# A change to a kernel

A Trainium2 kernel in Tile. Each change is traced through the code before it is run; then its result is given, and at the end why.

## The inputs

The reference program's inputs, by name, type and shape:

~~~text
x: float32 [8, 256, 512]
fside_S2_0: float32 [256]
ctx_2048: float32 [8, 256, 512]
mask_BxSx4224_bf0: bool [8, 256, 1056]
L0_attn_Wq: float32 [512, 512]
L0_attn_Wk: float32 [128, 512]
L0_attn_Wv: float32 [128, 512]
L0_attn_Wo: float32 [512, 512]
L0_attn_lambda_q1: float32 [16]
L0_attn_lambda_k1: float32 [16]
L0_attn_lambda_q2: float32 [16]
L0_attn_lambda_k2: float32 [16]
L0_attn_ln_w: float32 [32]
L0_xattn_k: float32 [32, 512]
L0_ffn_gate_up_proj: float32 [8, 704, 512]
L0_ffn_down_proj: float32 [8, 512, 352]
L0_ffn_router_w: float32 [8, 512]
L1_attn_w_qkv: float32 [1536, 512]
L1_attn_w_o: float32 [512, 512]
L1_xattn_wq: float32 [512, 512]
L1_xattn_wk: float32 [512, 512]
L1_xattn_wv: float32 [512, 512]
L1_xattn_wo: float32 [512, 512]
L1_ffn_W_gate: float32 [16, 512]
L1_ffn_W_qkv: float32 [1536, 512]
~~~

## The kernel

This version passes the check below. Parts that the changes do not touch are left out, as marked.

~~~python
# ... lines 1 to 4 stand in the diff
from concourse import mybir
from concourse._compat import with_exitstack
from concourse.masks import make_identity
F32 = mybir.dt.float32
BF16 = mybir.dt.bfloat16
AF = mybir.ActivationFunctionType
ALU = mybir.AluOpType
AX = mybir.AxisListType
PSUM = bass.MemoryType.PSUM
P = 128
B, S, D = 8, 256, 512
NT = B * S // P
TPG = 4
NG = NT // TPG
GT = TPG * P
KB = D // P
EPS = 1e-5
FAR = 1.0e30
H0, HD0 = 16, 16
LAMBDA_INIT = 0.8 - 0.6 * math.exp(-0.3 * 12)
H1, HD1 = 16, 32
NHEAD = 8
NH = S // NHEAD
E, FF = 8, 352
FCH = [(0, 128), (128, 128), (256, 96)]
KPAD = 128 + D
NB = 2 * B * S // P + E - 1
NS = 2 * B * S // P + E // 2
# ... lines 33 to 38 stand in the diff
    xin = a["x"].rearrange("b s d -> (b s) d").rearrange("(t p) d -> p t d", p=P)
    cin = a["ctx_2048"].rearrange("b s d -> (b s) d").rearrange("(t p) d -> p t d", p=P)
    xout = out.rearrange("b s d -> (b s) d").rearrange("(t p) d -> p t d", p=P)
    const = ctx.enter_context(tc.tile_pool(name="const", bufs=1))
    small = ctx.enter_context(tc.tile_pool(name="small", bufs=4))
    def x_tiles(pool):
        return [pool.tile([P, D], F32, tag=f"x{t}", name=f"x{t}") for t in range(NT)]
    rt = ctx.enter_context(tc.tile_pool(name="m_rt", bufs=1))
    x = []
    x_first = ExitStack()
    x.extend(x_tiles(x_first.enter_context(tc.tile_pool(name="xa", bufs=1))))
# ... lines 50 to 53 left out
    ident = const.tile([P, P], F32, tag="ident", name="ident")
    make_identity(nc, ident)
    ident_b = const.tile([P, P], BF16, tag="ident_b", name="ident_b")
    nc.vector.tensor_copy(ident_b, ident)
    pick = const.tile([P, 32], F32, tag="pick", name="pick")
    nc.vector.tensor_reduce(pick, ident.rearrange("p (s j) -> p j s", s=4), AX.X, ALU.add)
    ones_v = const.tile([P, 32], F32, tag="ones_v", name="ones_v")
    nc.gpsimd.memset(ones_v, 1.0)
    neg_half = const.tile([P, H1], F32, tag="neg_half", name="neg_half")
    nc.gpsimd.memset(neg_half, -0.5)
    dram = ctx.enter_context(tc.tile_pool(name="dram", bufs=1, space=bass.MemoryType.DRAM))
    filters = dram.tile([NH, P, KPAD], F32, tag="filters", name="filters")
    xd = dram.tile([NT, P, D], F32, tag="xd", name="xd")
# ... lines 67 to 72 stand in the diff
            nc.sync.dma_start(
                out=filters[h : h + n],
                in_=a["L0_xattn_k"][h : h + n].unsqueeze(1).broadcast_to([n, P, KPAD]),
            )
    def toeplitz(h):
        flat = filters[h].rearrange("m c -> (m c)")[KPAD - D :]
        return flat.rearrange("(m c) -> m c", c=KPAD - 1)[:, :D]
    flip = [0]
    def evacuate(dst, src):
# ... lines 82 to 86 left out
    def wait_for(ins, name, reason):
        tc.add_manual_dep(
# ... lines 89 to 91 left out
            reason=reason,
        )
    def load_w(slot, at, src, cols, behind=None):
        view = slot[:, at : at + KB * cols].rearrange("p (k c) -> p k c", k=KB)
        ins = nc.sync.dma_start(out=view, in_=src.rearrange("(k p) c -> p k c", p=P))
        if behind:
            wait_for(ins.ins, behind, "not among the tokens' transfers")
# ... lines 99 to 103 left out
    def moments(mv, src):
        st = small.tile([P, 6], F32, tag="bn_st", name="bn_st")
        nc.vector.bn_stats(out=st, in_=src)
        nc.vector.bn_aggr(out=mv, in_=st)
    def norm_later(dst, src, later=lambda f: f()):
# ... lines 109 to 117 left out
    def transpose(psum, dst, src, tag="tr"):
        pt = psum.tile([P, KB, P], F32, tag=tag, name="pt")
        for k in range(KB):
            nc.tensor.transpose(pt[:, k, :], src[:, k * P : (k + 1) * P], ident)
        evacuate(dst, pt)
    def project(ps, lhsT, rhs, n=KB):
        for k in range(n):
            nc.tensor.matmul(ps, lhsT=lhsT(k), rhs=rhs(k), start=(k == 0), stop=(k == n - 1))
    MM, TR = 0.86, 0.45
    def product_steps(tile, lhsT, rhs, done):
        ps = []
        def step(k):
            if k == 0:
                ps.append(tile())
            nc.tensor.matmul(
                ps[0], lhsT=lhsT(k), rhs=rhs(k), start=(k == 0), stop=(k == KB - 1)
            )
            if k == KB - 1:
                done(ps[0])
        return [(MM, lambda k=k: step(k)) for k in range(KB)]
    def turned(pools, dst, src, tag="mm"):
        pt = pools.tile([P, KB, P], F32, tag=tag, name="pt")
# ... lines 140 to 150 stand in the diff
        r = work.tile([P, D], F32, tag="row", name="res", bufs=3)
        nc.vector.tensor_tensor(r, ps, x[t], ALU.add)
        at(1, "mid", norm_later(x[t], r, lambda f: at(0, "end", f)))
    class Pipeline:
        def __init__(self):
            self.steps = []
        def push(self, *stages):
            self.steps.append(list(stages))
            for step in reversed(self.steps):
                step.pop(0)()
            self.steps = [step for step in self.steps if step]
# ... lines 162 to 166 left out
    def diff_attention():
# ... lines 168 to 170 left out
        wk = load_w(w, 2048, a["L0_attn_Wk"], P)
        wq_in = load_w(w, 0, a["L0_attn_Wq"], D)
        wv = load_w(w, 2560, a["L0_attn_Wv"], P)
        wo = w[:, 3072:5120].rearrange("p (k c) -> p k c", k=KB)
# ... lines 175 to 190 left out
        wq = w[:, 5120:7168].rearrange("p (k c) -> p k c", k=KB)
# ... lines 192 to 199 left out
        half = const.tile([P, 2], F32, tag="half", name="half")
# ... lines 201 to 223 left out
            qT = work.tile([P, KB, GT], F32, tag="qT", name="qT")
# ... lines 225 to 229 left out
                    ps.append(pools.tile([P, TPG, P], F32, tag="mm", name="ps_v"))
# ... lines 231 to 247 left out
                        lambda: pools.tile([P, GT], F32, tag="mm", name="ps_k"),
# ... lines 249 to 293 left out
                ps = pools.tile([P, 2, 4], F32, tag="mm", name="ps_ss")
# ... lines 295 to 303 left out
                at(0, "end", lambda: nc.gpsimd.tensor_tensor(rr, rr, neg_half[:, :8], ALU.pow))
# ... lines 305 to 307 left out
                pt = pools.tile([P, 2, P], F32, tag="mm", name="pt_rr")
# ... lines 309 to 322 left out
        last = []
# ... lines 324 to 336 left out
                ps = pools.tile([P, H0], F32, tag="mm", name="ps_ss")
# ... lines 338 to 344 left out
                    wide[i] = work.tile([P, H0, 32], F32, tag="wide", name="wide")
# ... lines 346 to 354 left out
                pt = pools.tile([P, KB, P], F32, tag="mm", name="pt_rr")
# ... lines 356 to 363 left out
                at(1, "fill", out_tile(work, pools, t0 + i, yT, at))
# ... lines 365 to 370 left out
    def long_conv(router, load_experts, xh, ch, ps_t, meanwhile):
        skip = a["fside_S2_0"]
        with ExitStack() as st:
            work = st.enter_context(
                tc.tile_pool(name="c_work", bufs=2, side="right", reuse_waits="tile")
            )
            psum = st.enter_context(tc.tile_pool(name="c_ps", bufs=6, space=PSUM))
# ... lines 378 to 383 left out
            def turn(t):
                transpose(ps_t, xh[t % 2][:, :, t // 2, :], x[t])
# ... lines 386 to 397 left out
                kv = work.tile([P, KB, B, NHEAD, NHEAD], F32, tag="kv", name="kv")
# ... lines 399 to 448 left out
    def first_max(pool, p, n, iota, val, onehot):
        m = p.shape[1]
        shape = [P, m, n]
        nc.vector.tensor_reduce(val, p, AX.X, ALU.max)
        c = pool.tile(shape, F32, tag="fm", name="fm")
        nc.vector.tensor_tensor(c, p, val.unsqueeze(2).broadcast_to(shape), ALU.is_equal)
        nc.vector.tensor_tensor(c, c, iota.unsqueeze(1).broadcast_to(shape), ALU.mult)
        at = pool.tile([P, m], F32, tag="fm_at", name="fm_at")
        nc.vector.tensor_reduce(at, c, AX.X, ALU.min)
        nc.vector.tensor_tensor(
            onehot,
            iota.unsqueeze(1).broadcast_to(shape),
            at.unsqueeze(2).broadcast_to(shape),
            ALU.is_equal,
        )
    def softmax_small(pool, p, n):
        m = p.shape[1]
        shape = [P, m, n]
        mx = pool.tile([P, m], F32, tag="sm_mx", name="sm_mx")
        nc.vector.tensor_reduce(mx, p, AX.X, ALU.max)
        nc.vector.tensor_tensor(p, p, mx.unsqueeze(2).broadcast_to(shape), ALU.subtract)
        nc.scalar.activation(p, p, AF.Exp)
        nc.vector.tensor_reduce(mx, p, AX.X, ALU.add)
        nc.vector.reciprocal(mx, mx)
        nc.vector.tensor_tensor(p, p, mx.unsqueeze(2).broadcast_to(shape), ALU.mult)
    def index_row(pool, n, name):
        r = pool.tile([P, n], F32, tag=name, name=name)
        nc.gpsimd.iota(
            r,
            pattern=[[1, n]],
            base=-n,
            channel_multiplier=0,
            allow_small_or_imprecise_dtypes=True,
        )
        return r
    def experts(rt):
        wide = ExitStack()
# ... lines 486 to 506 left out
        idx = index_row(rt, E, "idx_e")
        before = rt.tile([P, P], F32, tag="before", name="before")
        ones = rt.tile([P, P], F32, tag="ones_m", name="ones_m")
        base = rt.tile([P, E], F32, tag="base", name="base")
        taken = rt.tile([P, PH, E], F32, tag="taken", name="taken")
        v12 = rt.tile([P, 2, NT], F32, tag="v12", name="v12")
        slots = rt.tile([P, 2, NT], mybir.dt.int32, tag="slots", name="slots")
# ... lines 514 to 591 left out
                def choose():
                    norm(PH - 1)
                    lg = rt.tile(shape, F32, tag="lg", name="lg", bufs=2)
                    nc.vector.tensor_tensor(
                        lg,
                        mv[:, :, 0:1].broadcast_to(shape),
                        csum.unsqueeze(1).broadcast_to(shape),
                        ALU.mult,
                    )
                    nc.vector.tensor_tensor(lg, raw, lg, ALU.subtract)
                    nc.vector.tensor_tensor(
                        lg, lg, rstd.unsqueeze(2).broadcast_to(shape), ALU.mult
                    )
                    softmax_small(rt, lg, E)
                    first_max(rt, lg, E, idx, v1, o1)
                    nc.vector.scalar_tensor_tensor(lg, o1, -2.0, lg, ALU.mult, ALU.add)
                    first_max(rt, lg, E, idx, v2, o2)
                    nc.vector.tensor_tensor(o, o1, o2, ALU.add)
                    for i in range(1, PH):
                        nc.vector.tensor_tensor(
                            taken[:, i, :], taken[:, i - 1, :], o[:, i - 1, :], ALU.add
                        )
                def send():
                    ps = ps_t.tile(shape, F32, tag="tr", name="ps_pl")
                    nc.tensor.matmul(ps, lhsT=before, rhs=o, start=True, stop=False)
                    nc.tensor.matmul(ps, lhsT=ones, rhs=taken, start=False, stop=True)
                    place = rt.tile(shape, F32, tag="place", name="place", bufs=2)
                    nc.vector.tensor_tensor(
                        place, ps, base.unsqueeze(1).broadcast_to(shape), ALU.add
                    )
                    for j, oj in enumerate((o1, o2)):
                        nc.vector.tensor_tensor(oj, oj, place, ALU.mult)
                        sj = rt.tile([P, PH], F32, tag="sj", name="sj", bufs=2)
                        nc.vector.tensor_reduce(sj, oj, AX.X, ALU.add)
                        nc.vector.tensor_copy(slots[:, j, half:NT:2], sj)
                    why = "every token has its own slots"
                    for i, t in enumerate(tiles):
                        for j in range(2):
                            ins = nc.gpsimd.indirect_dma_start(
                                out=xs[:, :],
                                out_offset=bass.IndirectOffsetOnAxis(
                                    ap=slots[:, j, t : t + 1], axis=0
                                ),
                                in_=xn[i],
                                in_offset=None,
                            )
                            for group in ("dispatch0", "dispatch1"):
                                tc.declare_no_dep(ins.ins, group=group, reason=why)
                            tc.add_to_no_dep_group(f"dispatch{half}", ins.ins)
                            if half == 0:
                                sent.append(ins.ins.name)
# ... lines 643 to 700 left out
            ex = rt.tile([P, NB], F32, tag="ex", name="ex")[:, :count]
# ... lines 702 to 705 left out
            row = rt.tile([P, NB], F32, tag="row", name="row_b")[:, :count]
# ... lines 707 to 737 left out
        def blocks(ps_t, buffers, late_tokens, meanwhile):
            with ExitStack() as st:
                late = st.enter_context(tc.tile_pool(name="m_dn", bufs=1, side="right", reuse_waits="tile"))
                work = st.enter_context(tc.tile_pool(name="m_work", bufs=2, side="right", reuse_waits="tile"))
                psum = st.enter_context(tc.tile_pool(name="m_ps", bufs=2, space=PSUM))
                xb, behind = {}, []
                why = "made on the chip by a minimum with the last one"
                def load(b):
                    half = int(b >= NE)
                    n = b - half * NE
                    e = nc.values_load(
                        tables["ex", half][0:1, n : n + 1],
                        engines=(mybir.EngineType.PE,),
                        min_val=0,
                        max_val=E - 1,
                        skip_runtime_bounds_check_because=why,
                    )
                    row = nc.values_load(
                        tables["row", half][0:1, n : n + 1],
                        engines=(mybir.EngineType.SP,),
                        min_val=0,
                        max_val=E * ROWS - P,
                        skip_runtime_bounds_check_because=why,
                    )
                    to = buffers[b % len(buffers)]
                    ins = nc.sync.dma_start(out=to, in_=xs[bass.ds(row, P), :])
                    if half == 0:
                        tc.declare_no_dep(
                            ins.ins,
                            group="dispatch1",
                            reason="all slots of these blocks are of tokens of the first half",
                        )
                        for name in sent:
                            wait_for(ins.ins, name, "the tokens of the first half")
                    xb[b] = e, row, to
# ... lines 773 to 783 left out
                def turn(b):
                    xT[b] = work.tile([P, KB, P], F32, tag="xT", name="xT_b")
                    if b < NE:
                        turned(ps_t, xT[b], xb[b][2], "tr")
                    else:
                        transpose(ps_t, xT[b], xb[b][2])
# ... lines 790 to 873 left out
                count = nc.values_load(
                    tables["count"][0:1, 0:1],
                    min_val=0,
                    max_val=NB - NE,
                    skip_runtime_bounds_check_because="a count of blocks",
# ... lines 879 to 890 left out
        def combine(t, buffers):
# ... lines 892 to 894 left out
            def load():
                nc.sync.dma_start(out=x[t], in_=xd[t])
                for j in range(2):
                    nc.gpsimd.indirect_dma_start(
                        out=y[j],
                        out_offset=None,
                        in_=ys[:, :],
                        in_offset=bass.IndirectOffsetOnAxis(ap=slots[:, j, t : t + 1], axis=0),
                    )
            def add(later=lambda f: f()):
                for j in range(2):
                    nc.vector.scalar_tensor_tensor(
                        x[t], y[j], v12[:, j, t : t + 1], x[t], ALU.mult, ALU.add
# ... lines 908 to 914 stand in the diff
            mybir.EngineType.DVE,
            mybir.EngineType.Activation,
            mybir.EngineType.Pool,
        }
        with ExitStack() as st:
            work = st.enter_context(tc.tile_pool(name=f"{name}_work", bufs=2))
            ps_sc = st.enter_context(tc.tile_pool(name=f"{name}_sc", bufs=1, space=PSUM))
            ps_pv = st.enter_context(tc.tile_pool(name=f"{name}_pv", bufs=1, space=PSUM))
            pools = st.enter_context(tc.tile_pool(name=f"{name}_ps", bufs=3, space=PSUM))
            st.enter_context(tc.manual_schedule(engines=engines))
            neg, terms = [], []
            for i in range(2):
                neg.append(work.tile([P, 3, 4, upb], F32, tag=f"neg{i}", name="neg", bufs=1))
# ... lines 928 to 938 left out
            def maxima(u):
                g, b, c = unit(u)
                q, k, _ = groups[g]
                ps = ps_sc.tile([P, 4, D], F32, tag="sc", name="ps_q")
                block = ps[:, :, : 3 * P].rearrange("p s (j k) -> p s j k", j=3)
                for j, (i, keys) in enumerate(((0, 0), (1, 1), (1, 0))):
                    for s in range(4):
                        rows = slice(32 * s, 32 * s + 32)
# ... lines 947 to 953 left out
                d = work.tile([P, 3, 4, P], F32, tag="rows", name="rows", bufs=1 if name == "s" else 2)
# ... lines 955 to 979 left out
            def turn(n):
                ps = pools.tile([P, 2, P], F32, tag="mm", name="ps_n")
                for i in range(2):
                    for s in range(4):
                        nc.tensor.matmul(
                            ps[32 * s : 32 * s + 32, i, :],
                            lhsT=terms[n % 2][:, i, s, :],
                            rhs=ident_b,
                            start=True,
                            stop=True,
                        )
                negT[n] = work.tile([P, S], BF16, tag="negT", name="negT")
                nc.scalar.copy(negT[n], ps.rearrange("p i c -> p (i c)"))
# ... lines 993 to 995 left out
                ps = ps_sc.tile([P, 4, D], F32, tag="sc", name="ps_k")
# ... lines 997 to 1030 left out
            def products(u):
# ... lines 1032 to 1034 left out
                late = u >= units - upb
# ... lines 1036 to 1048 left out
                first = p[:, 0:3:2] if late else p[:, 0:4:3]
# ... lines 1050 to 1062 left out
                if gather:
                    gather(work, pools, at, yT[u // upb], u // upb, c, ps[:, 0, :], r)
                else:
                    nc.vector.tensor_tensor(yT[u // upb][:, c, :], ps[:, 0, :], r, ALU.mult)
            upg = 2 * upb
            units = upg * NG
            wait = upb + 1
            lag = wait + 1
            now = [0]
            events = {}
# ... lines 1073 to 1079 stand in the diff
                    events.setdefault((now[0] + slots, place), []).append(f)
            def happen(place):
                for f in events.pop((now[0], place), []):
                    f()
            def fill(budget):
                while budget > 0.3:
                    if not current:
                        if after and after[0][0] <= now[0]:
                            due[0] = units + 99
                            current.extend(after.pop(0)[1])
# ... lines 1090 to 1102 left out
            def need(slot):
# ... lines 1104 to 1169 left out
    def feature_block(pools, r, xT, w, at, c, scale=1.0):
        cs = slice(at + c * P, at + (c + 1) * P)
        return product_steps(
            lambda: pools.tile([P, GT], F32, tag="mm", name="ps_f"),
            lambda k: w[:, k, cs],
            lambda k: xT[0][:, k, :],
            lambda ps: nc.scalar.mul(r[:, c, :], ps, scale),
        )
    def token_block(pools, xT, w, at, ti, done):
        return product_steps(
            lambda: pools.tile([P, D], F32, tag="mm", name="ps_t"),
            lambda k: xT[0][:, k, ti * P : (ti + 1) * P],
            lambda k: w[:, k, at : at + D],
            done,
        )
    def out_block(pools, yT, i, w, done):
        return product_steps(
            lambda: pools.tile([P, D], F32, tag="mm", name="ps_o"),
# ... lines 1188 to 1195 left out
    def self_attention(wqkv, wo, arrive):
        for steps in zip(*[arrive(t) for t in range(TPG)]):
            for f in steps:
                f()
        def prepare(work, pools, g, at, here):
            qT = work.tile([P, KB, GT], F32, tag="qT", name="qT")
# ... lines 1202 to 1207 left out
            if g + 1 < NG:
                for ti in range(TPG):
                    load, add, norm = arrive((g + 1) * TPG + ti)
                    first = max(0, 2 * KB * g - 1 + ti)
# ... lines 1212 to 1214 left out
            for ti in range(TPG):
                need.append(
                    (
                        5 + ti // 2 * (4 if g == NG - 1 else 2),
                        token_block(
                            pools, xT, wqkv, 2 * D, ti,
                            lambda ps, ti=ti: nc.scalar.copy(v[:, ti, :], ps),
# ... lines 1222 to 1241 left out
    def quadrants(m):
        return [[m[:, 2 * j : 2 * j + 2, i * S : (i + 1) * S] for j in range(2)] for i in range(2)]
    def seven_weights(work, w, eng):
        (a11, a12), (a21, a22) = quadrants(w)
        sums = [work.tile([P, 2, S], F32, tag="ws", name="ws", bufs=9) for _ in range(3)]
        eng.tensor_tensor(sums[0], a21, a22, ALU.add)
        eng.tensor_tensor(sums[1], sums[0], a11, ALU.subtract)
        eng.tensor_tensor(sums[2], a12, sums[1], ALU.subtract)
        eng.tensor_tensor(a21, a11, a21, ALU.subtract)
# ... lines 1251 to 1262 stand in the diff
            rows, cols = (tokens, weights) if token_major else (weights, tokens)
            for i in range(2):
                project(
                    ps[:, i, :],
                    lambda k: rows[n][:, k, i * P : (i + 1) * P],
                    lambda k: cols[n][:, k, :],
                    n=2,
                )
# ... lines 1271 to 1288 stand in the diff
            sc, sm = [], []
            def scores():
                for i in range(2):
                    ps = ps_s.tile([P, 2 * S], F32, tag="sc", name="ps_x")
                    q = lambda k: qT[:, k, q0 + i * P : q0 + (i + 1) * P]
                    project(ps[:, :S], q, lambda k: ctxT[:, k, :])
                    project(ps[:, S:], q, lambda k: kT[:, k, q0 : q0 + S])
                    mx = small.tile([P, 1], F32, tag="xmx", name="xmx")
                    nc.vector.tensor_reduce(mx, ps, AX.X, ALU.max, negate=True)
                    nc.vector.tensor_scalar(mx, mx, scale, None, ALU.mult)
                    sc.append(work.tile([P, 2 * S], F32, tag="sc", name="sc_x"))
                    sm.append(small.tile([P, 1], F32, tag="xsm", name="xsm"))
                    nc.scalar.activation(sc[i], ps, AF.Exp, bias=mx, scale=scale, accum_out=sm[i])
                    nc.vector.reciprocal(sm[i], sm[i])
            def products():
# ... lines 1304 to 1306 left out
                yT.append(work.tile([P, KB, S], F32, tag="yT", name="yT_x", bufs=1))
                for f in range(0, KB, 2):
                    po = pools.tile([P, 2, S], F32, tag="pv", name="po_x", bufs=2)
                    for i in range(2):
                        cols = slice((f + i) * P, (f + i + 1) * P)
                        project(
# ... lines 1313 to 1315 left out
                        )
                    nc.scalar.copy(yT[0][:, f : f + 2, :], po)
            def out():
                for i in range(2):
                    ps = pools.tile([P, D], F32, tag="mm", name="ps_o")
                    project(
# ... lines 1322 to 1328 stand in the diff
            return scores, products, out
        with ExitStack() as st:
            work = st.enter_context(tc.tile_pool(name="x_work", bufs=2))
            pools = st.enter_context(tc.tile_pool(name="x_ps", bufs=4, space=PSUM))
            ps_s = st.enter_context(tc.tile_pool(name="x_pss", bufs=2, space=PSUM))
            wq7 = seven_weights(work, wq, nc.vector)
            wk7 = seven_weights(work, wk, nc.gpsimd)
            wv7 = seven_weights(work, wv, nc.gpsimd)
            pipe = Pipeline()
            for g in range(NG):
                ctxs = []
                for n in range(2 * g, 2 * g + 2):
                    cx = work.tile([P, 2, D], F32, tag="cx", name="cx_x")
                    nc.sync.dma_start(out=cx, in_=cin[:, 2 * n : 2 * n + 2, :])
                    ctxT = work.tile([P, KB, S], F32, tag="ctxT", name="ctxT_x")
                    nc.sync.dma_start(out=ctxT, in_=ctx_d[:, :, n * S : (n + 1) * S])
                    ctxs.append((cx, ctxT))
                xT = work.tile([P, KB, GT], F32, tag="xT", name="xT", bufs=1)
                for ti in range(TPG):
                    transpose(pools, xT[:, :, ti * P : (ti + 1) * P], x[g * TPG + ti], "mm")
                x7 = seven_tokens(work, xT)
                qT = work.tile([P, KB, GT], F32, tag="qT", name="qT", bufs=1)
# ... lines 1351 to 1359 stand in the diff
                for n, (cx, ctxT) in zip(range(2 * g, 2 * g + 2), ctxs):
                    pipe.push(*batch(work, pools, ps_s, n, qT, kT, v, cx, ctxT))
            pipe.flush()
    def routed_weights(w):
# ... lines 1364 to 1442 stand in the diff
                ps = pools.tile([P, KB, P], F32, tag="mm", name="ps_y")
                for k in range(KB):
                    nc.tensor.transpose(ps[:, k, :], yT[:, k, i * P : (i + 1) * P], ident)
                add_norm_later(work, t, ps.rearrange("p k d -> p (k d)"), at)
                at(1, "mid", lambda: nc.sync.dma_start(out=xout[:, t, :], in_=x[t]))
            for i in range(2):
# ... lines 1449 to 1455 stand in the diff
        pool = st_self.enter_context(
            tc.tile_pool(name="w_self", bufs=1, side="right", reuse_waits="tile")
        )
        w = pool.tile([P, 2 * half], F32, tag="w", name="w_l1a")
        with ExitStack() as st_blocks:
            pool = st_blocks.enter_context(
                tc.tile_pool(name="c_half", bufs=1, side="right", reuse_waits="tile")
            )
            first = pool.tile([P, 2 * half], F32, tag="first", name="first_h")
            ps_t = st_blocks.enter_context(tc.tile_pool(name="c_pst", bufs=2, space=PSUM))
# ... lines 1466 to 1486 left out
        x[:] = x_tiles(ctx.enter_context(tc.tile_pool(name="xb", bufs=1)))
        st_cross = ExitStack()
        pool = st_cross.enter_context(tc.tile_pool(name="w_cross", bufs=1))
        w_x = pool.tile([P, 8192], F32, tag="w", name="w_l1x")
        w_cross = []
        def arrive(t):
            load, add, norm = combine(t, w_x)
            def last():
                norm()
                if t == NT - 1:
# ... lines 1497 to 1507 stand in the diff
    "ctx_2048",
    "L0_attn_lambda_q1",
    "L0_attn_lambda_k1",
    "L0_attn_lambda_q2",
    "L0_attn_lambda_k2",
    "L0_attn_ln_w",
# ... lines 1514 to 1551 left out
~~~

## The check

Each version is built for the chip and then run in the instruction-level simulator with its race detector on. The run must end, and the outputs must be finite and agree with the reference within bounds. A version can fail by a data race, a semaphore race, a deadlock, NaN or inf, wrong values, a read of memory that it has not written, or a refusal by the build. The simulator fills memory that was never written with NaN and refuses most reads of bytes that still belong to an earlier tile. Tile gives a tile its slot at its first write; tiles of one tag take their slots in the order in which the code first writes them, while other ready work may be reordered; a deadlock over slots is found when the kernel is built. The race detector takes semaphore waits and drains, with what follows from them, as order. Queue order serves between TensorE's matmuls and transposes, except in the row-tile case below; on another engine it does not order a compute instruction's write after an earlier compute instruction's read, whatever the distance. It also counts as data races, when nothing orders them, two engines on one PSUM bank and 32-partition quadrant, reads included; two matmuls from different row tiles of one tiling mode into one bank and quadrant; and two Pool instructions in which different Q7 cores both read or both write the same 16 partitions, the cores being counted from each operand's start partition. A wait on an engine's compute instruction covers its earlier compute instructions. Most reads of SBUF or PSUM bytes last written under another tensor's name are refused, padding included.

## Change 1, to the kernel above

~~~diff
--- before.py
+++ after.py
@@ -1,4 +1,5 @@
 import math
+from bisect import insort
 from contextlib import ExitStack
 import concourse.bass as bass
 import concourse.tile as tile
@@ -33,6 +34,7 @@
 ROWS = B * S + P
 PH = NT // 2
 NE = (PH * 2 * P - E * (P - 1) - 1) // P + 1
+NKB = PH + H1 - 1
 @with_exitstack
 def decoder_kernel(ctx: ExitStack, tc: tile.TileContext, a: dict, out: bass.AP):
     nc = tc.nc
@@ -67,6 +69,7 @@
     xs = dram.tile([E * ROWS, D], F32, tag="xs", name="xs")
     ys = dram.tile([E * ROWS, D], F32, tag="ys", name="ys")
     ctx_d = dram.tile([P, KB, B * S], F32, tag="ctx_d", name="ctx_d")
+    kv_d = [dram.tile([NKB * P, 2 * HD1], F32, tag=f"kv{i}", name=f"kv{i}") for i in range(2)]
     def spread_filters():
         n = NH // 4
         for h in range(0, NH, n):
@@ -140,11 +143,11 @@
         for k in range(KB):
             nc.tensor.transpose(pt[:, k, :], src[:, k * P : (k + 1) * P], ident)
         nc.scalar.copy(dst, pt)
-    def turned_group(work, pools, g):
+    def turned_group(work, pools, g, tag="xT"):
         xT = []
         def step(ti):
             if ti == 0:
-                xT.append(work.tile([P, KB, GT], F32, tag="xT", name="xT", bufs=1))
+                xT.append(work.tile([P, KB, GT], F32, tag=tag, name="xT", bufs=1))
             turned(pools, xT[0][:, :, ti * P : (ti + 1) * P], x[g * TPG + ti])
         return xT, [(0, [(TR, lambda ti=ti: step(ti))]) for ti in range(TPG)]
     def add_norm_later(work, t, ps, at):
@@ -908,7 +911,7 @@
                     )
                 norm.append(norm_later(x[t], x[t], later))
             return load, add, lambda: norm[0]()
-        return clear_slots, load_experts, load_gu_last, router, blocks, combine, wide
+        return clear_slots, load_experts, load_gu_last, router, blocks, combine, wide, (before, ones)
     def causal_attention(name, prepare, finish, upb=KB, gather=None):
         engines = {
             mybir.EngineType.PE,
@@ -1073,7 +1076,9 @@
             queue, after, current = [], [], []
             due = [0]
             def at(slots, place, f):
-                if place == "fill":
+                if place == "due":
+                    at(slots, "start", lambda: insort(queue, f, key=lambda piece: piece[0]))
+                elif place == "fill":
                     after.append((now[0] + slots, f))
                     after.sort(key=lambda piece: piece[0])
                 else:
@@ -1251,12 +1256,12 @@
         return a11, a12, sums[1], a21, a22, sums[0], sums[2]
     def seven_tokens(work, xT):
         (b11, b21), (b12, b22) = quadrants(xT)
-        t = work.tile([P, 4, 2, S], F32, tag="ts", name="ts", bufs=1)
+        t = work.tile([P, 3, 2, S], F32, tag="ts", name="ts", bufs=1)
         nc.vector.tensor_tensor(t[:, 0], b12, b11, ALU.subtract)
-        nc.gpsimd.tensor_tensor(t[:, 2], b22, b12, ALU.subtract)
         nc.vector.tensor_tensor(t[:, 1], b22, t[:, 0], ALU.subtract)
-        nc.vector.tensor_tensor(t[:, 3], b21, t[:, 1], ALU.subtract)
-        return b11, b21, t[:, 1], t[:, 2], t[:, 3], t[:, 0], b22
+        nc.gpsimd.tensor_tensor(b12, b22, b12, ALU.subtract)
+        nc.vector.tensor_tensor(t[:, 2], b21, t[:, 1], ALU.subtract)
+        return b11, b21, t[:, 1], b12, t[:, 2], t[:, 0], b22
     def seven_products(work, pools, weights, tokens, dst, token_major=False):
         def product(n):
             ps = pools.tile([P, 2, S], F32, tag="mm", name="ps_7")
@@ -1271,18 +1276,19 @@
             return ps
         def part(name):
             return work.tile([P, 2, S], F32, tag=name, name=name, bufs=1)
-        p1, u2, u3 = part("p1"), part("u2"), part("u3")
+        p1, u2 = part("p1"), part("u2")
         add = lambda out, ps, other: nc.vector.tensor_tensor(out, ps, other, ALU.add)
         nc.scalar.copy(p1, product(0))
         add(dst(0, 0), product(1), p1)
         add(u2, product(2), p1)
+        u3 = part("p1")
         add(u3, product(3), u2)
         add(dst(1, 0), product(4), u3)
         ps = product(5)
         add(dst(1, 1), ps, u3)
         add(u2, ps, u2)
         add(dst(0, 1), product(6), u2)
-    def cross_attention(wq, wk, wv, wo):
+    def cross_attention(wq, wk, wv, wo, half):
         scale = D**-0.5
         def batch(work, pools, ps_s, n, qT, kT, v, cx, ctxT):
             q0 = n % 2 * S
@@ -1322,7 +1328,7 @@
                         ps, lambda k: yT[0][:, k, i * P : (i + 1) * P], lambda k: wo[:, k, :]
                     )
                     t = 2 * n + i
-                    r = work.tile([P, D], F32, tag="row", name="res")
+                    r = work.tile([P, D], F32, tag="row", name="res", bufs=3)
                     nc.vector.scalar_tensor_tensor(r, ps, sm[i], x[t], ALU.mult, ALU.add)
                     layernorm(x[t], r)
             yT = []
@@ -1351,9 +1357,27 @@
                 q = quadrants(qT)
                 seven_products(work, pools, wq7, x7, lambda i, l: q[l][i])
                 pipe.flush()
+                if g == NG - 1:
+                    steps = half.blocks(work, pools, evacuate)
+                    for f in steps[: NKB // 2]:
+                        f()
                 kT = work.tile([P, KB, GT], F32, tag="kT", name="kT", bufs=1)
                 k = quadrants(kT)
                 seven_products(work, pools, wk7, x7, lambda i, l: k[l][i])
+                if 0 < g < NG - 1:
+                    for ti in range(TPG):
+                        xt = work.tile([P, KB, P], F32, tag="xT_b", name="xT_g")
+                        transpose(pools, xt, x[(g - 1) * TPG + ti], "mm")
+                        half.gate(pools, (g - 1) * TPG + ti, lambda k: xt[:, k, :])
+                if g == NG - 2:
+                    half.choose()
+                    half.places(pools)
+                    half.send(range(PH))
+                if g == NG - 1:
+                    for f in steps[NKB // 2 :]:
+                        f()
+                    for t in range(PH):
+                        half.gather(t)
                 v = work.tile([P, TPG, D], F32, tag="v", name="v_x", bufs=1)
                 vq = quadrants(v)
                 seven_products(work, pools, wv7, x7, lambda i, l: vq[i][l], True)
@@ -1364,79 +1388,207 @@
         return load_w(w, 0, a["L1_ffn_W_qkv"], 3 * D), load_w(
             w, 3 * D * KB, a["L1_ffn_W_gate"], H1
         )
-    def routed_attention(wqkv, wg):
-        idx = index_row(const, H1, "idx_h")
+    class Heads:
+        def __init__(self, pool, counting, wqkv, wg, first, kv):
+            self.pool, self.first, self.kv, self.wg = pool, first, kv, wg
+            self.before, self.ones = counting
+            self.w = wqkv[:, :, D:].rearrange("p k (a h d) -> p k h a d", a=2, d=HD1)
+            self.logits = pool.tile([P, PH, H1], F32, tag="logits", name="logits")
+            self.top = pool.tile([P, PH], F32, tag=f"top{first}", name="top")
+            self.slots = pool.tile([P, PH], mybir.dt.int32, tag=f"slots{first}", name="slots_h")
+            self.heads = pool.tile([P, NKB], mybir.dt.int32, tag=f"heads{first}", name="i_head")
+            self.rows = kv_d[first // PH]
+        def tile(self, shape, name):
+            return self.pool.tile([P, *shape], F32, tag=name, name=name)
+        def gate(self, pools, t, xT):
+            ps = pools.tile([P, H1], F32, tag="mm", name="ps_g")
+            project(ps, xT, lambda k: self.wg[:, k, :])
+            nc.vector.tensor_copy(self.logits[:, t - self.first, :], ps)
+        def choose(self):
+            self.ind = self.tile([PH, H1], "ind")
+            softmax_small(self.pool, self.logits, H1)
+            first_max(self.pool, self.logits, H1, idx_h, self.top, self.ind)
+            self.taken = self.tile([PH, H1], "taken_h")
+            nc.vector.memset(self.taken[:, 0, :], 0.0)
+            for i in range(1, PH):
+                nc.vector.tensor_tensor(
+                    self.taken[:, i, :], self.taken[:, i - 1, :], self.ind[:, i - 1, :], ALU.add
+                )
+            self.all = self.tile([H1], "all_h")
+            nc.vector.tensor_tensor(
+                self.all, self.taken[:, PH - 1, :], self.ind[:, PH - 1, :], ALU.add
+            )
+        def places(self, pools):
+            ps = pools.tile([P, PH + 1, H1], F32, tag="mm", name="ps_pl")
+            nc.tensor.matmul(ps[:, PH, :], lhsT=self.ones, rhs=self.all, start=True, stop=True)
+            nc.tensor.matmul(ps[:, :PH, :], lhsT=self.before, rhs=self.ind, start=True, stop=False)
+            nc.tensor.matmul(ps[:, :PH, :], lhsT=self.ones, rhs=self.taken, start=False, stop=True)
+            shape = [P, H1, PH]
+            c = self.tile([NKB, H1], "c_h").rearrange("p b h -> p (b h)")[:, : H1 * PH].rearrange("p (m n) -> p m n", n=PH)
+            n = self.tile([H1], "n_h")
+            nc.vector.tensor_copy(n, ps[:, PH, :])
+            nc.vector.tensor_tensor(
+                c,
+                n.unsqueeze(2).broadcast_to(shape),
+                full_h.unsqueeze(1).broadcast_to(shape),
+                ALU.is_gt,
+            )
+            nb = self.tile([H1], "nb_h")
+            nc.vector.tensor_reduce(nb, c, AX.X, ALU.add)
+            shape = [P, H1, H1]
+            c = self.tile([NKB, H1], "c_h").rearrange("p b h -> p (b h)")[:, : H1 * H1].rearrange("p (m n) -> p m n", n=H1)
+            nc.vector.tensor_tensor(c, nb.unsqueeze(1).broadcast_to(shape), upto, ALU.mult)
+            end = self.tile([H1], "end_h")
+            nc.vector.tensor_reduce(end, c, AX.X, ALU.add)
+            base = self.tile([H1], "base_h")
+            nc.vector.tensor_tensor(base, end, nb, ALU.subtract)
+            nc.vector.tensor_scalar(base, base, float(P), None, ALU.mult)
+            place = self.tile([PH, H1], "place_h")
+            nc.vector.tensor_tensor(
+                place, ps[:, :PH, :], base.unsqueeze(1).broadcast_to([P, PH, H1]), ALU.add
+            )
+            nc.vector.tensor_tensor(place, place, self.ind, ALU.mult)
+            slot = self.tile([PH], "slot_h")
+            nc.vector.tensor_reduce(slot, place, AX.X, ALU.add)
+            nc.vector.tensor_copy(self.slots, slot)
+            shape = [P, NKB, H1]
+            c = self.tile([NKB, H1], "c_h").rearrange("p b h -> p (b h)")[:, : NKB * H1].rearrange("p (m n) -> p m n", n=H1)
+            nc.vector.tensor_tensor(
+                c,
+                end.unsqueeze(1).broadcast_to(shape),
+                blk_h.unsqueeze(2).broadcast_to(shape),
+                ALU.is_le,
+            )
+            ex = self.tile([NKB], "ex_h")
+            nc.vector.tensor_reduce(ex, c, AX.X, ALU.add)
+            nc.vector.tensor_scalar(ex, ex, float(H1 - 1), None, ALU.min)
+            nc.vector.tensor_copy(self.heads, ex)
+        def send(self, tiles):
+            for i in tiles:
+                ins = nc.gpsimd.indirect_dma_start(
+                    out=xs[:, :],
+                    out_offset=bass.IndirectOffsetOnAxis(ap=self.slots[:, i : i + 1], axis=0),
+                    in_=x[self.first + i],
+                    in_offset=None,
+                )
+                group = f"heads{self.first}"
+                tc.declare_no_dep(ins.ins, group=group, reason="every token has its own slot")
+                tc.add_to_no_dep_group(group, ins.ins)
+        def blocks(self, work, pools, copy):
+            xb, xT, out = {}, {}, []
+            def load(b):
+                if b < NKB:
+                    xb[b] = work.tile([P, D], F32, tag="row", name="xb_h", bufs=3)
+                    nc.sync.dma_start(out=xb[b], in_=xs[b * P : (b + 1) * P, :])
+            def turn(b):
+                if b < NKB:
+                    pt = pools.tile([P, KB, P], F32, tag="mm", name="pt_h")
+                    for k in range(KB):
+                        nc.tensor.transpose(pt[:, k, :], xb[b][:, k * P : (k + 1) * P], ident)
+                    xT[b] = work.tile([P, KB, P], F32, tag="xT_b", name="xT_h")
+                    copy(xT[b], pt)
+                    del xb[b]
+                    load(b + 3)
+            def step(b):
+                if b == 0:
+                    for i in range(3):
+                        load(i)
+                    turn(0)
+                turn(b + 1)
+                e = nc.values_load(
+                    self.heads[0:1, b : b + 1],
+                    engines=(mybir.EngineType.PE,),
+                    min_val=0,
+                    max_val=H1 - 1,
+                    skip_runtime_bounds_check_because="made on the chip by a minimum with the last one",
+                )
+                if b % 8 == 0:
+                    out.append(pools.tile([P, 8, 2, HD1], F32, tag="mm", name="ps_kv"))
+                xT_b = xT.pop(b)
+                for k in range(KB):
+                    nc.tensor.matmul(
+                        out[-1][:, b % 8],
+                        lhsT=xT_b[:, k, :],
+                        rhs=self.w[:, k, bass.ds(e, 1)],
+                        start=(k == 0),
+                        stop=(k == KB - 1),
+                    )
+                n = b % 8 + 1
+                if n == 8 or b == NKB - 1:
+                    y = work.tile([P, 8, 2 * HD1], F32, tag="sc", name="kv_b")
+                    copy(y[:, :n], out.pop()[:, :n].rearrange("p b a d -> p b (a d)"))
+                    rows = self.rows[(b + 1 - n) * P : (b + 1) * P, :]
+                    nc.sync.dma_start(out=rows.rearrange("(b p) c -> p b c", p=P), in_=y[:, :n])
+            return [lambda b=b: step(b) for b in range(NKB)]
+        def gather(self, t):
+            i = t - self.first
+            nc.gpsimd.indirect_dma_start(
+                out=self.kv[:, t, :],
+                out_offset=None,
+                in_=self.rows[:, :],
+                in_offset=bass.IndirectOffsetOnAxis(ap=self.slots[:, i : i + 1], axis=0),
+            )
+    def routed_attention(wqkv, wg, halves, kv):
         def prepare(work, pools, g, at, here):
             qT = work.tile([P, KB, GT], F32, tag="qT", name="qT")
             kT = work.tile([P, GT], F32, tag="kT1", name="kT1")
             v = work.tile([P, TPG, HD1], F32, tag="v1", name="v1_r")
-            k4 = work.tile([P, TPG, 4, HD1], F32, tag="k4", name="k4")
-            ind = work.tile([P, TPG, H1], F32, tag="ind", name="ind")
-            itop = work.tile([P, TPG, H1], F32, tag="itop", name="itop")
-            def gates():
-                ps = pools.tile([P, TPG, H1], F32, tag="mm", name="ps_g")
-                for ti in range(TPG):
-                    project(
-                        ps[:, ti, :],
-                        lambda k: xT[0][:, k, ti * P : (ti + 1) * P],
-                        lambda k: wg[:, k, :],
-                    )
-                gate = work.tile([P, TPG, H1], F32, tag="gate", name="gate")
-                nc.vector.tensor_copy(gate, ps)
-                softmax_small(work, gate, H1)
-                top = work.tile([P, TPG], F32, tag="top", name="top")
-                first_max(work, gate, H1, idx, top, ind)
+            tiles = slice(g * TPG, (g + 1) * TPG)
+            half = halves[g // 2]
+            def keys_turned():
+                rows = kv[:, tiles, :]
+                k4 = work.tile([P, TPG, 4, HD1], F32, tag="k4", name="k4")
+                shape = [P, TPG, 4, HD1]
+                nc.scalar.copy(k4, rows[:, :, :HD1].unsqueeze(2).broadcast_to(shape))
+                top = half.top[:, g % 2 * TPG : (g % 2 + 1) * TPG]
                 nc.vector.tensor_tensor(
-                    itop, ind, top.unsqueeze(2).broadcast_to([P, TPG, H1]), ALU.mult
-                )
-            def chosen(dst, ps, by):
-                sel = work.tile([P, H1, HD1], F32, tag="sel", name="sel")
-                nc.vector.tensor_tensor(
-                    sel,
-                    ps.rearrange("p (h d) -> p h d", d=HD1),
-                    by.unsqueeze(2).broadcast_to([P, H1, HD1]),
-                    ALU.mult,
-                )
-                nc.vector.tensor_reduce(dst, sel.rearrange("p h d -> p d h"), AX.X, ALU.add)
-            def key(ti, ps):
-                k = k4[:, ti]
-                chosen(k[:, 0, :], ps, ind[:, ti, :])
-                nc.vector.tensor_copy(k[:, 1:4, :], k[:, 0:1, :].broadcast_to([P, 3, HD1]))
-            def keys_turned():
+                    v, rows[:, :, HD1:], top.unsqueeze(2).broadcast_to([P, TPG, HD1]), ALU.mult
+                )
                 pt = pools.tile([P, TPG, P], F32, tag="mm", name="pt_k")
                 for ti in range(TPG):
                     nc.tensor.transpose(
                         pt[:, ti, :], k4[:, ti].rearrange("p r d -> p (r d)"), ident
                     )
                 nc.scalar.copy(kT, pt.rearrange("p t q -> p (t q)"))
-            xT, need = turned_group(work, pools, g)
-            need.append((0, [(0.8, gates)]))
+            if g < 2:
+                xT, need = turned_group(work, pools, g)
+            else:
+                xT, need = late[g], []
             need.append((0, feature_block(pools, qT, xT, wqkv, 0, 0, HD1**-0.5)))
-            for ti in range(TPG):
-                need.append(
-                    (0, token_block(pools, xT, wqkv, D, ti, lambda ps, ti=ti: key(ti, ps)))
-                )
-            for c in range(1, 3):
-                need.append((0, feature_block(pools, qT, xT, wqkv, 0, c, HD1**-0.5)))
-            need.append((0, [(TR, keys_turned)]))
-            for c in range(3, KB):
+            keys = [(TR, keys_turned)]
+            if g < 2:
+                need.append((0, keys))
+            else:
+                at(2 * KB * g - 1 - here, "due", (2 * KB * g, keys))
+            for c in range(1, KB):
                 need.append((c, feature_block(pools, qT, xT, wqkv, 0, c, HD1**-0.5)))
-            for ti in range(TPG):
-                need.append(
-                    (
-                        5 + ti // 2 * (4 if g == NG - 1 else 2),
-                        token_block(
-                            pools, xT, wqkv, 2 * D, ti,
-                            lambda ps, ti=ti: chosen(v[:, ti, :], ps, itop[:, ti, :]),
-                        ),
-                    )
-                )
+            if g == 0:
+                half = halves[1]
+                for n in range(2, NG):
+                    late[n], turns = turned_group(work, pools, n, f"xT{n}")
+                    for ti, (_, steps) in enumerate(turns):
+                        t = n * TPG + ti
+                        tokens = lambda k, n=n, ti=ti: late[n][0][:, k, ti * P : (ti + 1) * P]
+                        gate = lambda t=t, tokens=tokens: half.gate(pools, t, tokens)
+                        need.append((n + ti // 2, steps + [(0.2, gate)]))
+                at(4, "mid", half.choose)
+                at(5, "fill", [(0.4, lambda: half.places(pools))])
+                for i in range(PH):
+                    at(6 + i // 3, "end", lambda i=i: half.send([i]))
+                steps = half.blocks(work, pools, nc.scalar.copy)
+                for i in range(4):
+                    piece = [(1.0, f) for f in steps[NKB * i // 4 : NKB * (i + 1) // 4]]
+                    at(10, "due", (11 + i, piece))
+                for i in range(PH):
+                    at(14 + i // TPG, "end", lambda i=i: half.gather(PH + i))
+            need.sort(key=lambda piece: piece[0])
             return (
                 need,
                 lambda rows, c, at, n: qT[rows, c, at : at + n],
                 lambda rows, c, at, n: kT[rows, at : at + n],
                 lambda k, h: v[:, k, :],
             )
+        late = {}
         def finish(work, pools, t0, yT, at):
             def out(i):
                 t = t0 + i
@@ -1449,7 +1601,7 @@
                 at(1, "fill", [(TR, lambda i=i: out(i))])
             return 2 * TR
         causal_attention("r", prepare, finish)
-    clear_slots, load_experts, load_gu_last, router, blocks, combine, wide = experts(rt)
+    clear_slots, load_experts, load_gu_last, router, blocks, combine, wide, counting = experts(rt)
     diff_attention()
     with ExitStack() as st_self:
         half = B * P * KB
@@ -1497,11 +1649,37 @@
                     w_cross.extend(cross_weights(w_x))
             return load, add, last
         self_attention(*w_self, arrive)
-    with tc.tile_pool(name="w_routed", bufs=1, side="right") as pool:
+    with ExitStack() as st:
+        pool = st.enter_context(tc.tile_pool(name="w_routed", bufs=1, side="right"))
         w_routed = routed_weights(pool.tile([P, 6400], F32, tag="w", name="w_l1f"))
-        cross_attention(*w_cross)
+        pool = st.enter_context(tc.tile_pool(name="h_rt", bufs=1, side="right"))
+        idx_h = index_row(pool, H1, "idx_h")
+        full_h = pool.tile([P, PH], F32, tag="full_h", name="full_h")
+        blk_h = pool.tile([P, NKB], F32, tag="blk_h", name="blk_h")
+        for row, step in ((full_h, P), (blk_h, 1)):
+            nc.gpsimd.iota(
+                row,
+                pattern=[[step, row.shape[-1]]],
+                base=0,
+                channel_multiplier=0,
+                allow_small_or_imprecise_dtypes=True,
+            )
+        upto = pool.tile([P, H1, H1], F32, tag="upto", name="upto")
+        nc.gpsimd.memset(upto, 1.0)
+        nc.gpsimd.affine_select(
+            out=upto,
+            in_=upto,
+            compare_op=ALU.is_ge,
+            fill=0.0,
+            base=0,
+            pattern=[[1, H1], [-1, H1]],
+            channel_multiplier=0,
+        )
+        kv = pool.tile([P, NT, 2 * HD1], F32, tag="kv", name="kv_t")
+        halves = [Heads(pool, counting, *w_routed, i * PH, kv) for i in range(2)]
+        cross_attention(*w_cross, halves[0])
         st_cross.close()
-        routed_attention(*w_routed)
+        routed_attention(*w_routed, halves, kv)
 _AS_IS = [
     "x",
     "fside_S2_0",
~~~

### Trace

1. The diff, hunk by hunk.
 - Imports: `insort`. `NKB = PH + H1 - 1`, with NT = 16 and PH = 8, is 23.
 - `kv_d`: two DRAM tiles of [2944, 64].
 - `turned_group`: the tag becomes a parameter.
 - `experts` also returns `(before, ones)`.
 - `at` gains the place "due", which inserts a piece into `queue` by its key.
 - `seven_tokens`: `ts` shrinks from 4 parts to 3, and b22 - b12 goes in place over b12.
 - `seven_products`: `u3` reuses tag "p1".
 - `cross_attention`: parameter `half`, tag "row" with bufs=3, new gates, blocks and gathers.
 - `Heads`: gate, choose, places, send, blocks, gather; it uses `xs`, `kv_d`, and tags "mm", "row", "xT_b", "sc".
 - `routed_attention`: keys and values come from `kv`; the second half's routing is scheduled inside group 0.
 - Tail: pool `h_rt`, its constants, `kv`, two `Heads`, the new calls.

2. `seven_tokens`. Does anything still need the old b12? `t[:, 0]` reads it before `nc.gpsimd.tensor_tensor(b12, b22, b12, ALU.subtract)`, and `t[:, 1]` reads b22 and t0 only. The returned tuple puts b12 where t[:, 2] stood and t[:, 2] where t[:, 3] stood. The gates transpose `x` into their own `xt`, so no printed line wants the old quadrant of `xT`. The write after the Vector read is a tracked dependency on one tile. Closed.

3. `u3 = part("p1")`. The last read of p1 is `add(u2, product(2), p1)`; u3 is first written by `add(u3, product(3), u2)`, after it. With bufs=1 the new tile waits for that read, which needs nothing later. Closed.

4. First half in cross attention. At g = 1 tiles 0 to 3 are gated, and at g = 2 tiles 4 to 7. `pipe.flush()` stands earlier in the same trip, so the batches of g-1 have all been emitted and `x` there is final. At g = 2 `choose`, `places` and `send` follow; at g = 3 come the blocks. `logits` has 8 columns, indexed by `t - self.first` = 0..7, all written before `softmax_small`. Closed.

5. `places`. `full_h` is 0, 128, ..., 896, so counting `n > full_h` gives ceil(n/128) for n up to 1024. The worst total is 15 heads with one token plus ceil(1009/128) = 8, which is 23 = NKB. `upto` keeps 1 where m - n >= 0, so `end` is an inclusive sum and `base` the exclusive one. In PSUM, `ps` takes 9*16*4 = 576 bytes of one bank. The group on `ps[:, PH, :]` ends before the second opens; the second start clears bits and not data, as the Trainium skill's PSUM page states. Closed. Whether `before` is strict is left out.

6. `blocks` in cross, g = 3. Steps 0 to 10 turn blocks up to 11 and load up to 14, so xb 12, 13, 14 fill the three "row" slots across the `wk7` products. Those products use "mm", "p1" and "u2", not "row". One "mm" slot of four stays with `ps_kv` for blocks 8 to 15, and the other three turn over. Writes to `kv_d` cover blocks 0..7, 8..15 and 16..22, hence all 2944 rows before `gather`. `ps_kv` is 8*64*4 = 2048 bytes, one bank, and each four-matmul group closes before the next starts. Closed.

7. Do the loads of `xs` meet unwritten rows? Rows 0 to 2943 are read, while 1024 tokens are sent; padding rows keep what the experts or `clear_slots` left. The body of `clear_slots` is left out, so this stays open.

8. `routed_attention`, group 0. Which `Heads` does each closure see? The function sets `half = halves[g // 2]`, which is `halves[0]` at g = 0. It then defines `keys_turned`, whose body reads `top = half.top[:, g % 2 * TPG : (g % 2 + 1) * TPG]`. Further down the same call runs:
 `if g == 0:` / `half = halves[1]`.
 Both assignments bind one local variable of `prepare`. A nested function looks that variable up when called, not when defined. `keys = [(TR, keys_turned)]` only stores the function, `need.append((0, keys))` only queues it, and `need` is returned. So the call takes place after the rebinding, with `half` equal to `halves[1]`.

9. Is the top of `halves[1]` written by then? `halves[1].top` has tag "top8" and is written only by `first_max(..., self.top, self.ind)` in `choose`. For that object `choose` is booked by `at(4, "mid", half.choose)`, four slots after the booking. The keys piece of g = 0 is due at slot 0, since its scores need `kT`. Moreover `choose` needs the gates of tiles 8 to 15, whose pieces are due at `n + ti // 2` = 2 to 4. The multiply `rows[:, :, HD1:] * top` into `v` therefore comes in program order before any write of "top8". No other line writes that tile; `halves[0].choose` wrote "top0", another tag and another tile.

10. Could the read be harmless? Tile gives a tile its slot at its first write, and this tile has had none. Tile by itself draws no dependency of this read on a write that comes later in the code. Whatever the bytes, they are not this tile's: never written or left by another tile. If such a read were let through, the values of tiles 0 to 3 would be scaled by NaN or by foreign numbers. Groups 1 to 3 do not rebind `half`, so they read the right top. The other closures of g = 0, `gate`, `half.places`, `half.send` and `half.gather`, want `halves[1]` and get it.

11. Remaining places. `kv` for tiles 0 to 7 is gathered in cross, before routed attention reads it. For tiles 8 to 15 the gathers are booked at slots 14 and 15, and group 2's keys are inserted at 15 with due 16. In the routed blocks, xb can hold all three "row" slots between pieces while `add_norm_later` also takes "row"; whether an output tile falls between two pieces depends on scheduling lines that are left out. It is a possible stall, not a shown one.

12. Weighing. The rebinding of `half` is certain on every schedule, because it is fixed while the Python code runs: the keys piece of group 0 reads "top8" ahead of its only writer. The "row" slots and the padding rows of `xs` are only possible faults. The forecast is a read of memory never written, met at `keys_turned` of group 0; NaN in `v` would be the consequence if the read were not refused.

Verdict before the run: it reads memory that it has not written, or goes out of bounds (chance of passing: 4 in 100).

### Result

The version read memory that it had not written, or went out of bounds.

~~~text
RuntimeError: Attempt to read data for sbuf tensor top_11841 (id: 1313) accessed memory that's potentially conflicting with
  - w_l1a_5072 (line 1611, id: 453)
~~~

## Trying a fix

Steps 8 and 9 found it: `top_11841` (id 1313) is likely `halves[1].top`, and `w_l1a_5072` (line 1611, id 453) the earlier owner of its bytes. `keys_turned` must keep its own group's object; a default argument supplies that and leaves the second half's calls alone.

~~~diff
--- before.py
+++ after.py
@@ -1535,6 +1535,5 @@
             v = work.tile([P, TPG, HD1], F32, tag="v1", name="v1_r")
             tiles = slice(g * TPG, (g + 1) * TPG)
-            half = halves[g // 2]
-            def keys_turned():
+            def keys_turned(half=halves[g // 2]):
                 rows = kv[:, tiles, :]
                 k4 = work.tile([P, TPG, 4, HD1], F32, tag="k4", name="k4")
~~~

The default is evaluated at definition, so groups 0 and 1 read "top0", written in cross attention, and groups 2 and 3 read "top8" after `choose`. No tile or byte is added, and the failing version already got through the build. What may still hide is `places`, only a "fill" piece at 5, running after the sends at 6, or a race in the second half's schedule. Neither is shown, so passing is more likely than not. Chance of passing: 80 in 100.

The patched version passed the check.

The run confirms that binding `half` at the definition is enough for this check; the patched version was not run on a chip. The patch cures the fault and gives up no part of the change. By the code, a second name for `halves[1]` under `if g == 0:`, used by the closures of the second half, would mend it as well. The order that the forecast doubted, `places` at 5 before the sends from 6 on, passed here in this one schedule, which does not prove the booking for others.

## Why change 1 failed

The deciding rule is Python's late binding, with a read ahead of the tile's only write; it comes from the code, and the refusal comes from the message.

Before the change, `gates` and the key and value steps of a group shared tiles made in that group's own `prepare` call, each name bound once, and `gates` was queued ahead of them.

A chip would be harmed (not run): the code would scale the first four token tiles' values by something other than their gate.

The trace in hindsight. Steps 8 and 9 decided it, and for the real cause.

Step 12 is false in "NaN in `v` would be the consequence if the read were not refused": the message names an earlier tile of weights at those bytes, so leftover weights are likely, as step 10 allowed with "foreign numbers". These recounts hold: 23 blocks, 2944 rows, 576 and 2048 bytes, gate keys 2 to 4.

Step 7 rested on the omitted body of `clear_slots`, and step 11's "row" stall on omitted scheduling lines. Both code paths stand in the patched version, which ended with finite, agreeing outputs, so neither failed it in the check.

To carry over. When a change queues closures for later, check every variable they capture for a rebinding between the definition and the call, by a later line or a later trip of a loop, and trace which tile the call then reads and whether that tile is written before the call.
